# Moving the tensor engine's routing-count matmuls from the end of a pipeline step to inside it

A Trainium2 kernel in raw Bass, reviewed for correctness before it was run.

## The reference

~~~python
import numpy as np
import jax
import jax.numpy as jnp
def _softmax(x, axis=-1):
    return jax.nn.softmax(x, axis=axis)
def _gelu(x):
    return jax.nn.gelu(x, approximate=True)
def _silu(x):
    return jax.nn.silu(x)
def _sigmoid(x):
    return jax.nn.sigmoid(x)
def _layernorm(x, axis=-1, eps=1e-05):
    m = jnp.mean(x, axis=axis, keepdims=True)
    v = jnp.var(x, axis=axis, keepdims=True)
    return (x - m) / jnp.sqrt(v + eps)
def _scatter_add(tgt, idx, src, axis=0):
    return tgt.at[idx].add(src)
def _segment_sum(src, seg, n):
    return jax.ops.segment_sum(src, seg, n)
kernel_name = 'mk_adj_ffn_d1_adj_r2_2e9622'
def setup_inputs(seed: int=0):
    np.random.seed(seed)
    _w = jnp.asarray
    def _rec_inputs():
        import jax
        import jax.numpy as jnp
        _gk = jax.random.key(seed)
        x = -0.0005207 + 1.001 * jax.random.normal(jax.random.fold_in(_gk, 1), (64, 128, 128), jnp.float32)
        _w = (1.0 + jnp.arange(128, dtype=jnp.float32)) ** (-0.5)
        _w = _w / _w.mean()
        _pij = jnp.clip(0.0625 * _w[:, None] * _w[None, :], 0.0, 1.0)
        _a = jax.random.uniform(jax.random.fold_in(_gk, 2), (64, 128, 128)) < _pij
        adj = _a.astype(jnp.int32)
        return (x, adj)
    x, adj = _rec_inputs()
    def _L0_gnn_setup():
        import jax, jax.numpy as jnp
        import numpy as np
        ALPHA = 0.2
        NEG_INF = -9000000000000000.0
        key = jax.random.key(seed)
        k_h, k_adj, k_W, k_a = jax.random.split(key, 4)
        B, N, Din, Dout = (8, 512, 128, 128)
        h = jax.random.normal(k_h, (B, N, Din), dtype=jnp.float32)
        adj = jax.random.randint(k_adj, (B, N, N), 0, 2, dtype=jnp.int32)
        W = jax.random.normal(k_W, (Dout, Din), dtype=jnp.float32) * (1.0 / np.sqrt(Din))
        lim = np.float32(1.414 * np.sqrt(6.0 / (2 * Dout + 1)))
        a = jax.random.uniform(k_a, (2 * Dout, 1), dtype=jnp.float32, minval=-lim, maxval=lim)
        return {'h': h, 'adj': adj, 'W': W, 'a': a}
    _L0_gnn_all = _L0_gnn_setup()
    _L0_gnn_in = {k: v for k, v in _L0_gnn_all.items() if k in ('W', 'a')}
    del _L0_gnn_all
    def _L0_ffn_setup():
        import jax, jax.numpy as jnp
        import numpy as np
        D_MODEL = 128
        N_EXPERTS = 16
        HIDDEN = 256
        SCALE = 0.02
        key = jax.random.key(seed)
        ks = jax.random.split(key, 5)
        x = jax.random.normal(ks[0], (4, 4096, D_MODEL), dtype=jnp.float32)
        gate_w = jax.random.normal(ks[1], (D_MODEL, N_EXPERTS), dtype=jnp.float32) * SCALE
        gate_b = jnp.zeros((N_EXPERTS,), dtype=jnp.float32)
        w1 = jax.random.normal(ks[2], (N_EXPERTS, D_MODEL, HIDDEN), dtype=jnp.float32) * SCALE
        w2 = jax.random.normal(ks[3], (N_EXPERTS, D_MODEL, HIDDEN), dtype=jnp.float32) * SCALE
        w3 = jax.random.normal(ks[4], (N_EXPERTS, HIDDEN, D_MODEL), dtype=jnp.float32) * SCALE
        return {'x': x, 'gate_w': gate_w, 'gate_b': gate_b, 'w1': w1, 'w2': w2, 'w3': w3}
    _L0_ffn_all = _L0_ffn_setup()
    _L0_ffn_in = {k: v for k, v in _L0_ffn_all.items() if k in ('gate_w', 'gate_b', 'w1', 'w2', 'w3')}
    del _L0_ffn_all
    return {'x': x, 'adj': adj, 'L0_gnn_W': _L0_gnn_in['W'], 'L0_gnn_a': _L0_gnn_in['a'], 'L0_ffn_gate_w': _L0_ffn_in['gate_w'], 'L0_ffn_gate_b': _L0_ffn_in['gate_b'], 'L0_ffn_w1': _L0_ffn_in['w1'], 'L0_ffn_w2': _L0_ffn_in['w2'], 'L0_ffn_w3': _L0_ffn_in['w3']}
def reference(x, adj, L0_gnn_W, L0_gnn_a, L0_ffn_gate_w, L0_ffn_gate_b, L0_ffn_w1, L0_ffn_w2, L0_ffn_w3):
    import jax
    import jax.numpy as jnp
    def _L0_gnn_ref(h, adj, W, a):
        import jax, jax.numpy as jnp
        import numpy as np
        ALPHA = 0.2
        NEG_INF = -9000000000000000.0
        Wh = jnp.einsum('bnd,fd->bnf', h, W)
        F_ = Wh.shape[-1]
        a1 = a[:F_, 0]
        a2 = a[F_:, 0]
        src = Wh @ a1
        dst = Wh @ a2
        e = src[:, :, None] + dst[:, None, :]
        e = jnp.where(e > 0, e, ALPHA * e)
        e = jnp.where(adj > 0, e, NEG_INF)
        attention = jax.nn.softmax(e, axis=-1)
        h_prime = jnp.einsum('bij,bjf->bif', attention, Wh)
        return h_prime
    def _L0_ffn_ref(x, gate_w, gate_b, w1, w2, w3):
        import jax, jax.numpy as jnp
        import numpy as np
        D_MODEL = 128
        N_EXPERTS = 16
        HIDDEN = 256
        SCALE = 0.02
        n_experts = w1.shape[0]
        logits = jnp.einsum('bsd,de->bse', x, gate_w) + gate_b
        probs = jax.nn.softmax(logits, axis=-1)
        top_probs, top_idx = jax.lax.top_k(probs, 2)
        top_probs = top_probs / jnp.sum(top_probs, axis=-1, keepdims=True)
        dispatch = jnp.sum(jax.nn.one_hot(top_idx, n_experts, dtype=x.dtype) * top_probs[..., None], axis=-2)
        h1 = jnp.einsum('bsd,edh->bseh', x, w1)
        h2 = jnp.einsum('bsd,edh->bseh', x, w2)
        hidden = jax.nn.silu(h1) * h2
        expert_out = jnp.einsum('bseh,eho->bseo', hidden, w3)
        return jnp.einsum('bseo,bse->bso', expert_out, dispatch)
    x = x + _L0_gnn_ref(_layernorm(x, axis=-1), adj, L0_gnn_W, L0_gnn_a)
    x = x + _L0_ffn_ref(_layernorm(x, axis=-1), L0_ffn_gate_w, L0_ffn_gate_b, L0_ffn_w1, L0_ffn_w2, L0_ffn_w3)
    return x
_drawn_inputs = setup_inputs
def setup_inputs(seed=0):
    import zlib
    import numpy as np
    out = dict(_drawn_inputs(seed))
    spreads = {'L0_ffn_gate_b': (0.0, 0.8)}
    factors = {'L0_ffn_gate_w': 8.0, 'L0_ffn_w1': 8.0, 'L0_ffn_w2': 8.0, 'L0_ffn_w3': 8.0}
    for name, (base, spread) in spreads.items():
        noise = np.random.default_rng([zlib.crc32(name.encode()), seed]).standard_normal(out[name].shape)
        drawn = base * np.exp(spread * noise) if base else spread * noise
        out[name] = jnp.asarray(drawn.astype(out[name].dtype))
    for name, factor in factors.items():
        out[name] = (out[name] * factor).astype(out[name].dtype)
    return out
~~~

## The kernel before

This version passed the check below.

Parts that the change does not touch are left out, as marked.

~~~python
import concourse.bass as bass
from concourse import mybir
from contextlib import ExitStack
F32 = mybir.dt.float32
BF16 = mybir.dt.bfloat16
I32 = mybir.dt.int32
U32 = mybir.dt.uint32
ALU = mybir.AluOpType
ACT = mybir.ActivationFunctionType
AX = mybir.AxisListType
def gat_moe_kernel(nc: bass.Bass, x, adj, gnn_w, gnn_a, gate_w, gate_b, w1, w2, w3, out):
    NG, N, D = x.shape
    P = 128
    assert N == P and D == P
    GG = 4
    NI = NG // GG
    NE = gate_w.shape[1]
    HID = w1.shape[2]
    HC = HID // P
    SLOPE, EPS = 0.2, 1e-5
    MASKED = 9e15 / SLOPE
    QT = 4
    SIZES = (3, 3, 2, 3, 2, 3)
    BG = max(SIZES)
    BT = BG * GG
    NB = len(SIZES)
    assert sum(SIZES) == NI
    EARLY = 4
    RB = 6
    FIRST = [sum(SIZES[:b]) for b in range(NB + 1)]
    NL = 2
    NTA = min((FIRST[EARLY] * GG - NE) // QT, RB) * QT
    NT = -(-(NG + NE - 1) // QT) * QT
    NQA = NTA // QT
    NQ = NT // QT
# ... lines 36 to 38 left out
    DW = GATE + NL
    RBLK = NG + 1
    ZBLK = NE * RBLK
    XROWS = (ZBLK + 1) * P
    NOWHERE = 2 * XROWS
    xs = [nc.dram_tensor(f"sorted_rows{c}", (XROWS, DW), F32, kind="Internal").ap() for c in range(NL)]
    ctx = ExitStack()
    with ctx:
        def sb(name, shape, dt=F32):
            return ctx.enter_context(nc.sbuf_tensor(name, shape, dt))
        def sem(name):
            return ctx.enter_context(nc.semaphore(name))
        R = sb("R", [P, NG, DW])
        W12 = sb("W12", [P, NE * 2 * HID])
        W3 = sb("W3", [P, NE * HC * D])
        LG = sb("LG", [P, NG, NE])
        ROW = sb("ROW", [P, NG], U32)
        EID = sb("EID", [1, NL * NT + 2 * QT], I32)
        BLK = sb("BLK", [1, NL * NT], I32)
        PADS = sb("PADS", [1, NL * NE], I32)
# ... lines 59 to 99 left out
        TABLE_N = (32, 64, 96)
        TABLE_AT = ((384, 448), (128, 192), (256, 352))
        TABLE_FIRST = (0, NTA, NT)
        TE = BT * NE
# ... lines 104 to 124 left out
        bank = [ctx.enter_context(nc.psum_tensor(f"bank{i}", [P, 512], F32)) for i in range(8)]
# ... lines 126 to 160 left out
        def later(n, least):
            return not isinstance(n, int) or n >= least
        def phases(iteration, choose, place, settle, beside):
            for i in range(NI + 4):
                steps = {k: 0 <= i - k < NI for k in range(-1, 5)}
                chosen = [b for b in range(NB) if i == FIRST[b + 1] + 4]
                iteration(i, i % 2, lambda k: steps[k], chosen=chosen[0] if chosen else None)
                beside(i)
                for b in range(NB - 1):
                    if i == FIRST[b + 1] + 4:
                        place(b)
                    if i == FIRST[b + 1] + 5:
                        settle(b)
                    if i == FIRST[b + 1] + 3:
                        choose(b)
            choose(NB - 1)
        def values(engine, table, first, n, most):
            _, got = nc.values_load_multi_w_load_instructions(
                table[0:1, bass.ds(first, n)], engines=(engine,), min_val=0, max_val=most,
                skip_runtime_bounds_check_because="counted over the experts and their rows")
            return list(got)
        def experts(engine, q):
            return values(engine, EID, q * QT, QT, NE - 1)
        def uses(slot):
            return len(range(slot, NQ, RB))
        def list_run(eng, quad, peel=False):
            quad(0, 0, 0, first=True)
            if peel:
                for q in range(1, RB + 1):
                    quad(q, q, 0)
            with eng.Fori(1 if peel else 0, (NQ - 2) // RB) as r:
                for at in range(1, RB + 1):
                    quad(r * RB + at, at, r)
            quad(NQ - 1, 1, (NQ - 2) // RB, last=True)
        x_v = x.rearrange("g n d -> n g d")
        adj_v = adj.rearrange("g n m -> n g m")
        out_rows = out.rearrange("g n d -> (g n) d")
        @block.sync
        def _(sp):
            def load_group(i, par):
                if later(i, 2):
                    sp.wait_ge(mask_ready, i - 1)
                    sp.wait_ge(bn1, i - 1)
                sp.dma_start(R[:, bass.ds(i * GG, GG), D:2 * D], x_v[:, bass.ds(i * GG, GG), :]).then_inc(loaded[par], 16)
                sp.dma_start(adj_t[:, par, :].rearrange("p (g m) -> p g m", g=GG),
                             adj_v[:, bass.ds(i * GG, GG), :]).then_inc(loaded[par], 16)
            w12 = W12[:].rearrange("p (e k h) -> p e k h", e=NE, k=2)
            def load_expert(e):
                for k, w in enumerate((w1, w2)):
                    sp.dma_start(w12[:, bass.ds(e, 1), k, :],
                                 w[bass.ds(e, 1), :, :].rearrange("e d h -> d e h")).then_inc(weights_in, 16)
                sp.dma_start(W3[:, bass.ds(e * (HC * D), HC * D)].rearrange("p (c o) -> p c o", c=HC),
                             w3[bass.ds(e, 1), :, :].rearrange("e (c p) o -> p (e c) o", p=P)).then_inc(weights_in, 16)
            load_group(0, 0)
            sp.dma_start(Wg[:], gnn_w).then_inc(small_in, 16)
            for k in range(2):
                sp.dma_start(a12[:, k:k + 1], gnn_a[k * D:(k + 1) * D, :]).then_inc(small_in, 16)
            sp.dma_start(gw[:], gate_w).then_inc(small_in, 16)
            sp.dma_start(gb[:], gate_b.rearrange("(o e) -> o e", o=1).broadcast_to([P, NE])).then_inc(small_in, 16)
            load_group(1, 1)
            with sp.Fori(0, (NI - 2) // 2) as r:
                c = r * 2
                for odd in range(2):
                    load_group(c + odd + 2, odd)
                    load_expert(c + odd)
            for e in range(NI - 2, NE):
                load_expert(e)
            sp.wait_ge(consts, 2)
            for c in range(NL):
                sp.dma_start(xs[c][ZBLK * P:(ZBLK + 1) * P, :], pad[:]).then_inc(dump_set, 16)
            def load_quad(c, q, slot, nth):
                blocks = values(mybir.EngineType.SP, BLK, q * QT + c * NT, QT, ZBLK)
                if later(nth, 1):
                    sp.wait_ge(sent[slot], (nth + c * uses(slot)) * (16 * QT))
                for k in range(QT):
                    sp.dma_start(rows[:, slot * QT + k, :], xs[c][bass.ds(blocks[k] * P, P), :]).then_inc(xs_in[slot], 16)
            def load_up(q, par):
                for k, e in enumerate(values(mybir.EngineType.SP, EID, q * QT, 2, NE - 1)):
                    if later(q, 2):
                        sp.wait_ge(up_done, q * QT + k - (2 * QT - 1))
                    sp.dma_start(w_t[:, par, k, :], W12[:, bass.ds(e * (2 * HID), 2 * HID)]).then_inc(w_in[par][k], 16)
            def clear_pads(c, first, signal):
                for at in values(mybir.EngineType.SP, PADS, c * NE + first, QT, (NE * RBLK - 1) * P):
                    sp.dma_start(xs[c][bass.ds(at, P), :], pad[:]).then_inc(signal, 16)
            def looped_loads(c):
                with sp.Fori(1, (NQ - 2) // RB) as r:
                    for b in range(RB):
                        load_quad(c, r * RB + (b + 2), (b + 2) % RB, r + (b + 2) // RB)
                        load_up(r * RB + (c * NQ + b + 2), b % 2)
            sp.wait_ge(weights_in, 48 * NE)
            sp.wait_ge(table_ready, 1)
            for q in range(2):
                load_up(q, q)
            sp.wait_ge(dispatched_a, 16 * GG * FIRST[EARLY])
            for q in range(NQA):
                load_quad(0, q, q, 0)
            load_up(2, 0)
            sp.wait_ge(pads_ready, 1)
            for b in range(NE // QT):
                clear_pads(0, b * QT, pad_in[0])
            load_up(3, 1)
            for q in range(4, NQA):
                load_up(q, q % 2)
            sp.wait_ge(table_ready, 2)
            sp.wait_ge(dispatched_b, 16 * (NG - GG * FIRST[EARLY]))
            sp.wait_ge(dump_set, 16 * NL)
            sp.wait_ge(pad_in[0], 16 * NE)
            for q in range(NQA, RB):
                load_quad(0, q, q, 0)
                load_up(q, q % 2)
            for q in (RB, RB + 1):
                load_quad(0, q, q - RB, 1)
                load_up(q, q % 2)
            looped_loads(0)
            sp.wait_ge(table_ready, 3)
            for q in (NQ, NQ + 1):
                load_up(q, q % 2)
            for b in range(NE // QT):
                clear_pads(1, b * QT, pad_in[1])
            sp.wait_ge(pad_in[1], 16 * NE)
            for slot in range(RB):
                sp.wait_ge(sent[slot], 16 * QT * uses(slot))
            for q in range(2):
                load_quad(1, q, q, 0)
            for n in range(RB):
                load_quad(1, n + 2, (n + 2) % RB, (n + 2) // RB)
                load_up(NQ + n + 2, n % 2)
            looped_loads(1)
            for slot in range(RB):
                sp.wait_ge(sent[slot], 2 * 16 * QT * uses(slot))
        @block.tensor
        def _(pe):
            TH, TP, TH2, E, WH, HP, LO, RT = bank
            pe.wait_ge(small_in, 80)
            pe.wait_ge(const_steps, 11)
            pe.wait_ge(setup_v, 1)
            nc.tensor.transpose(TH[:, 0:P], Wg[:], ident[:])
            nc.tensor.matmul(TH[:, P:2 * P], Wg[:], a12b[:, 0, :], start=True, stop=True)
            nc.tensor.matmul(TH[:, 2 * P:3 * P], Wg[:], a12b[:, 1, :], start=True, stop=True).then_inc(setup_p, 1)
            Z = RT[:, 0:BT * NL * NE].rearrange("p (t c e) -> p t c e", c=NL, e=NE)
            nc.tensor.matmul(RT[:], ident[:], h2T[:], start=True, stop=True).then_inc(r_seeded, 1)
            pe.wait_ge(setup_v, 4)
            def turn(dst, src, last):
                for g in range(GG):
                    ins = nc.tensor.transpose(dst[:, g * P:(g + 1) * P], src(g), ident[:])
                ins.then_inc(last, 1)
            def iteration(i, par, has=lambda k: True, chosen=None):
                if has(2):
                    j = i - 2
                    if later(j, 1):
                        pe.wait_ge(probT_ready, j)
                    pe.wait_ge(exp_done, (j + 1) * GG)
                    turn(TP, lambda g: prob[:, par, g * N:(g + 1) * N], prob_turned)
                if has(4):
                    k = i - 4
                    pe.wait_ge(h2T_ready, k + 1)
                    if later(k, 1):
                        pe.wait_ge(logits_ready, k)
                    for g in range(GG):
                        ins = nc.tensor.matmul(LO[:, g * NE:(g + 1) * NE], h2T[:, g * N:(g + 1) * N], gw[:],
                                               start=True, stop=True)
                    ins.then_inc(logits_done, 1)
                if has(2):
                    pe.wait_ge(probT_ready, j + 1)
                    pe.wait_ge(wh_ready, j + 1)
                    if later(j, 1):
                        pe.wait_ge(x2_ready, j)
                    for g in range(GG):
                        ins = nc.tensor.matmul(HP[:, g * D:(g + 1) * D], probT[:, g * N:(g + 1) * N],
                                               Wh[:, par, g * D:(g + 1) * D], start=True, stop=True)
                    ins.then_inc(att_done, 1)
                if has(0):
                    pe.wait_ge(h_ready, i + 1)
                    if later(i, 1):
                        pe.wait_ge(hT_ready, i)
                    turn(TH, lambda g: h[:, par, g * D:(g + 1) * D], h_turned)
                if has(3):
                    k = i - 3
                    pe.wait_ge(h2_ready, k + 1)
                    if later(k, 1):
                        pe.wait_ge(h2T_ready, k)
                    turn(TH2, lambda g: R[:, k * GG + g, 0:D], h2_turned)
                if has(0):
                    pe.wait_ge(hT_ready, i + 1)
                    if later(i, 1):
                        pe.wait_ge(em_ready, i)
                    nc.tensor.matmul(E[:], dst_w[:], hT[:, par, :], start=True, stop=False)
                    for g in range(GG):
                        ins = nc.tensor.matmul(E[:, g * N:(g + 1) * N], hT[:, par, g * N:(g + 1) * N], src_w[:],
                                               start=False, stop=(g == GG - 1))
                    ins.then_inc(e_done, 1)
                    if later(i, 1):
                        pe.wait_ge(wh_ready, i)
                    for g in range(GG):
                        ins = nc.tensor.matmul(WH[:, g * D:(g + 1) * D], hT[:, par, g * N:(g + 1) * N], WgT[:],
                                               start=True, stop=True)
                    ins.then_inc(wh_done, 1)
            def choose(b):
                pass
            def place(b):
                nt = SIZES[b] * GG
                top = max(SIZES[b:]) * GG
                if b == EARLY:
                    pe.wait_ge(table_ready, 1)
                pe.wait_ge(r_chosen, b + 1)
                ins = nc.tensor.matmul(Z[:, 0:nt], before_bf[:], oh[:, 0:nt], start=False, stop=False, skip_group_check=True)
                for t in range(min(nt, top - 1)):
                    n = top - t - 1
                    ins = nc.tensor.matmul(Z[:, t + 1:top], ones_bf[:], oh[:, t:t + 1].broadcast_to([P, n, NL, NE]),
                                           start=False, stop=True, skip_group_check=True)
                ins.then_inc(r_pos, 1)
            def settle(b):
                nt = SIZES[b] * GG
                keep = min(nt, max(SIZES[b + 1:]) * GG) if b < NB - 1 else 1
                pe.wait_ge(r_read, b + 1)
                for t in range(1, nt):
                    n = min(t, keep)
                    nc.tensor.matmul(Z[:, 0:n], ones_bf[:], oh[:, t:t + 1].broadcast_to([P, n, NL, NE]),
                                     start=False, stop=False, skip_group_check=True)
                nc.tensor.matmul(Z[:, 0:keep], rest_bf[:], oh[:, 0:keep], start=False, stop=True,
                                 skip_group_check=True).then_inc(r_fixed, 1)
            def turn_table(l):
                pe.wait_ge(cols_ready, l + 1)
                for m in range(2):
                    at, n = TABLE_AT[l][m], TABLE_N[l]
                    ins = nc.tensor.matmul(RT[:, at:at + n], t_col[:, l, m:m + 1].broadcast_to([P, P]),
                                           ident[:, 0:n], start=(l > 0), stop=True, skip_group_check=True)
                ins.then_inc(cols_turned, 1)
            def beside(i):
                if i == FIRST[EARLY] + 6:
                    turn_table(0)
            phases(iteration, choose, place, settle, beside)
            XP, H, O = bank[0], bank[1:5], bank[5:7]
            pe.wait_ge(weights_in, 48 * NE)
            pe.wait_ge(table_ready, 1)
            def turn_rows(c, q, slot, nth):
                qa = q + c * NQ
                pe.wait_ge(xs_in[slot], (nth + c * uses(slot) + 1) * (16 * QT))
                if c or later(q, 1):
                    pe.wait_ge(xT_ready, qa)
                turn(XP, lambda k: rows[:, slot * QT + k, 0:D], xs_turned)
            def up(c, q, par, k):
                qa = q + c * NQ
                if k < 2:
                    pe.wait_ge(w_in[par][k], (q - par) * 8 + (c * (NQ // 2) + 1) * 16)
                else:
                    pe.wait_ge(w_copied, qa * 2 + (k - 1))
                if k == 0:
                    pe.wait_ge(xT_ready, qa + 1)
                if c or later(q, 1):
                    pe.wait_ge(hid_ready, qa * QT + k - (QT - 1))
                for m in range(2 * HC):
                    ins = nc.tensor.matmul(H[k][:, m * P:(m + 1) * P], w_t[:, par, k, m * P:(m + 1) * P],
                                           xT[:, par, k * P:(k + 1) * P], start=True, stop=True)
                ins.then_inc(up_done, 1)
            def down(c, q, k, e):
                t = q * QT + (c * NT + k)
                pe.wait_ge(hid_ready, t + 1)
                if c or later(q, 1) or k >= 2:
                    pe.wait_ge(row_ready, t - 1)
                for m in range(HC):
                    ins = nc.tensor.matmul(O[k % 2][:, 0:D], hidT[:, k, m * P:(m + 1) * P],
                                           W3[:, bass.ds(e * (HC * D) + m * D, D)], start=(m == 0), stop=(m == HC - 1))
                ins.then_inc(down_done, 1)
            for c in range(NL):
                turn_rows(c, 0, 0, 0)
                def quad(q, at, nth, first=False, last=False):
                    par = at % 2
                    if not first:
                        e_last = experts(mybir.EngineType.PE, q + (c * NQ - 1))[2:]
                    e = experts(mybir.EngineType.PE, q + c * NQ)
                    for k in range(QT):
                        up(c, q, par, k)
                        if first and c == 0 and k == 1:
                            place(NB - 1)
                        if first and c == 0 and k == 2:
                            settle(NB - 1)
                        if k == 1 and not last:
                            turn_rows(c, q + 1, (at + 1) % RB, nth + (at + 1) // RB)
                        if k >= 2:
                            down(c, q, k - 2, e[k - 2])
                        elif not first:
                            down(c, q - 1, k + 2, e_last[k])
                    if last:
                        for k in (2, 3):
                            down(c, q, k, e[k])
                    if c == 0 and isinstance(q, int) and q in (1, 2):
                        turn_table(q)
                list_run(pe, quad, peel=(c == 0))
        @block.scalar
        def _(act):
            TH, TP, TH2, E, WH, HP, LO, RT = bank
            def iteration(i, par, has=lambda k: True, chosen=None):
                if has(2):
                    j = i - 2
                    act.wait_ge(prob_turned, j + 1)
                    if later(j, 1):
                        act.wait_ge(att_done, j)
                    nc.scalar.activation(probT[:], TP[:], ACT.Copy).then_inc(probT_ready, 1)
                if has(3):
                    k = i - 3
                    act.wait_ge(shift_ready, k + 1)
                    for g in range(GG):
                        row = R[:, bass.ds(k * GG + g, 1), :].rearrange("p a d -> p (a d)")
                        ins = nc.scalar.activation(row[:, 0:D], row[:, D:2 * D], ACT.Identity,
                                                   bias=shift[:, 1 - par, g:g + 1],
                                                   scale=rstd[:, 1 - par, GG + g:GG + g + 1])
                    ins.then_inc(h2_ready, 1)
                if chosen is not None:
                    exp_of(chosen)
                if has(0):
                    act.wait_ge(h_turned, i + 1)
                    if later(i, 2):
                        act.wait_ge(wh_done, i - 1)
                    nc.scalar.activation(hT[:, par, :], TH[:], ACT.Copy).then_inc(hT_ready, 1)
                    act.wait_ge(loaded[par], 32 * (i // 2) + 32 if isinstance(i, int) else (i - par) * 16 + 32)
                    if later(i, 2):
                        act.wait_ge(em_ready, i - 1)
                    nc.scalar.activation(mask[:, par, :], adj_t[:, par, :], ACT.Relu, scale=2 * MASKED).then_inc(mask_ready, 1)
                if has(3):
                    act.wait_ge(h2_turned, k + 1)
                    if later(k, 1):
                        act.wait_ge(logits_done, k)
                    nc.scalar.activation(h2T[:], TH2[:], ACT.Copy).then_inc(h2T_ready, 1)
                if has(1):
                    j = i - 1
                    act.wait_ge(max_ready, j + 1)
                    if later(j, 2):
                        act.wait_ge(prob_turned, j - 1)
                        act.wait_ge(inv_ready, j - 1)
                    for g in range(GG):
                        nc.scalar.activation(prob[:, 1 - par, g * N:(g + 1) * N], lr[:, 1 - par, g * N:(g + 1) * N], ACT.Exp,
                                             bias=neg_max[:, 1 - par, g:g + 1],
                                             accum_out=row_sum[:, 1 - par, g:g + 1]).then_inc(exp_done, 1)
                if has(0):
                    act.wait_ge(wh_done, i + 1)
                    if later(i, 2):
                        act.wait_ge(att_done, i - 1)
                    nc.scalar.activation(Wh[:, par, :], WH[:], ACT.Copy).then_inc(wh_ready, 1)
            def exp_of(b):
                nt = SIZES[b] * GG
                act.wait_ge(r_diff, b + 1)
                nc.scalar.activation(r_e[:, 1, 0:nt], r_e[:, 0, 0:nt], ACT.Exp).then_inc(r_exp, 1)
            def choose(b):
                pass
            def place(b):
                pass
            def settle(b):
                pass
            phases(iteration, choose, place, settle, lambda i: None)
            XP, H = bank[0], bank[1:5]
            def copy_rows(c, q, par):
                qa = q + c * NQ
                act.wait_ge(xs_turned, qa + 1)
                if c or later(q, 2):
                    act.wait_ge(up_done, (qa - 1) * QT)
                nc.scalar.activation(xT[:, par, :], XP[:], ACT.Copy).then_inc(xT_ready, 1)
            def silu(t, k):
                act.wait_ge(up_done, t + 1)
                if later(t, 2):
                    act.wait_ge(hid_ready, t - 1)
                nc.scalar.activation(sil[:, k % 2, :], H[k][:, 0:HC * P], ACT.Silu).then_inc(silu_ready, 1)
            def copy_up(k, par, e):
                nc.scalar.activation(w_t[:, par, k, :], W12[:, bass.ds(e * (2 * HID), 2 * HID)], ACT.Copy).then_inc(w_copied, 1)
            def up_experts(q):
                return values(mybir.EngineType.Activation, EID, q * QT + 2, 2, NE - 1)
            act.wait_ge(weights_in, 48 * NE)
            act.wait_ge(table_ready, 1)
            for q in range(2):
                for k, e in zip((2, 3), up_experts(q)):
                    copy_up(k, q, e)
            for c in range(NL):
                copy_rows(c, 0, 0)
                if c == 0:
                    exp_of(NB - 1)
                    nc.scalar.activation(warm[:], ident[:, 0:1], ACT.Silu)
                def quad(q, at, nth, first=False, last=False):
                    par = at % 2
                    ahead = not (last and c == NL - 1)
                    for k in range(QT):
                        silu(q * QT + (c * NT + k), k)
                        if k == 1 and not last:
                            copy_rows(c, q + 1, 1 - par)
                        if k == 1 and ahead:
                            if c == 0 and at == NQA - 2:
                                act.wait_ge(table_ready, 2)
                            if c == 0 and at == RB:
                                act.wait_ge(table_ready, 3)
                            e = up_experts(q + (c * NQ + 2))
                        if k >= 2 and ahead:
                            copy_up(k, par, e[k - 2])
                list_run(act, quad)
        @block.vector
        def _(dve):
            TH, TP, TH2, E, WH, HP, LO, RT = bank
            V = nc.vector
            def carry():
                dve.wait_ge(const_steps, 17)
            def row(i, g):
                return R[:, bass.ds(i * GG + g, 1), D:2 * D].rearrange("p a d -> p (a d)")
            def stats_of(i, batch_par, col, bn):
                for g in range(GG):
                    ins = V.bn_stats(stats[:, batch_par, col + g, :], row(i, g))
                ins.then_inc(bn, 1)
            def aggregate(batch_par, col, ag):
                for g in range(GG):
                    V.bn_aggr(mv[:, batch_par, col + g, :], stats[:, batch_par, col + g, :]).then_inc(ag, 1)
            def normalize(i, dst, col, batch_par):
                for g in range(GG):
                    ins = V.tensor_scalar(dst(g), row(i, g), mv[:, batch_par, col + g, 0:1],
                                          rstd[:, batch_par, col + g:col + g + 1], ALU.subtract, ALU.mult)
                return ins
            def add_eps(i, batch_par, col, ag, var):
                dve.wait_ge(ag, (i + 1) * GG)
                V.tensor_scalar(var_eps[:, batch_par, col:col + GG], mv[:, batch_par, col:col + GG, 1], EPS, None, ALU.add)\
                    .then_inc(var, 1)
            def first_stats(i, par):
                dve.wait_ge(loaded[par], 32 * (i // 2) + 32 if isinstance(i, int) else (i - par) * 16 + 32)
                return i
            def iteration(i, par, has=lambda k: True, chosen=None):
                if has(1):
                    dve.wait_ge(e_done, i)
                    dve.wait_ge(mask_ready, i)
                    if later(i, 2):
                        dve.wait_ge(lr_ready, i - 1)
                    V.scalar_tensor_tensor(em[:], mask[:, 1 - par, :], -MASKED, E[:], ALU.add, ALU.min).then_inc(em_ready, 1)
                if has(0):
                    dve.wait_ge(rstd1_ready, i + 1)
                    if later(i, 2):
                        dve.wait_ge(h_turned, i - 1)
                    normalize(i, lambda g: h[:, par, g * D:(g + 1) * D], 0, 1 - par).then_inc(h_ready, 1)
                if has(1):
                    dve.wait_ge(em_ready, i)
                    if later(i, 3):
                        dve.wait_ge(exp_done, (i - 2) * GG)
                    V.scalar_tensor_tensor(lr[:, 1 - par, :], em[:], SLOPE, em[:], ALU.mult, ALU.max).then_inc(lr_ready, 1)
                if has(3):
                    dve.wait_ge(rstd2_ready, i - 2)
                    V.scalar_tensor_tensor(shift[:, 1 - par, :], mv[:, 1 - par, GG:2 * GG, 0], -1.0,
                                           rstd[:, 1 - par, GG:2 * GG], ALU.mult, ALU.mult).then_inc(shift_ready, 1)
                if has(2):
                    j = i - 2
                    dve.wait_ge(exp_done, (j + 1) * GG)
                    V.reciprocal(row_inv[:], row_sum[:, par, :]).then_inc(inv_ready, 1)
                if has(-1):
# ... lines 606 to 647 left out
            A_STEPS, B_STEPS = 10, 3
# ... lines 649 to 654 left out
            def choose(b):
# ... lines 656 to 660 left out
                for c in range(NL):
                    L = logits if c == 0 else te(r_c)
# ... lines 663 to 672 left out
                V.tensor_tensor(r_e[:, 0, 0:nt], r_m[:, 1, 0:nt], r_m[:, 0, 0:nt], ALU.subtract).then_inc(r_diff, 1)
            def place(b):
                link = chain(b_steps, b * B_STEPS)
                first, nt = FIRST[b] * GG, SIZES[b] * GG
                tiles = bass.ds(first, nt)
                gate = [R[:, tiles, GATE + c:GATE + c + 1].rearrange("p t o -> p (t o)") for c in range(NL)]
                dve.wait_ge(r_exp, b + 1)
                link(V.tensor_scalar(r_e[:, 2, 0:nt], r_e[:, 1, 0:nt], 1.0, None, ALU.add))
                link(V.reciprocal(gate[0], r_e[:, 2, 0:nt]))
                V.tensor_tensor(gate[1], r_e[:, 1, 0:nt], gate[0], ALU.mult)
# ... lines 683 to 690 left out
            def settle(b):
                pass
            step = chain(t_steps, 0)
            def scaled(counts, offset, n):
                step(V.scalar_tensor_tensor(t_n[:, 0, 0:n], counts, 1.0 / P, offset, ALU.mult, ALU.subtract))
            def rounded(dst, n):
                step(V.tensor_scalar(t_n[:, 1, 0:n], t_n[:, 0, 0:n], float(2 ** 23), None, ALU.add))
                return step(V.tensor_scalar(dst, t_n[:, 1, 0:n], float(2 ** 23), 0.0, ALU.subtract, ALU.max))
            def spread(l, n):
# ... lines 700 to 717 left out
            def beside(i):
# ... lines 719 to 727 left out
                if i == NI + 2:
                    step(V.tensor_scalar(t_cut[:], t_s[:, 0, 0:2, :], float(NTA), None, ALU.min))
                    step(V.tensor_tensor(t_used[:], t_cut[:, 1, :], t_cut[:, 0, :], ALU.subtract))
                    step(V.tensor_tensor(t_step[:, 0:NE - 1], t_used[:, 1:NE], t_used[:, 0:NE - 1], ALU.subtract))
                    step(V.tensor_scalar(b_jump[:, 0:NE - 1], t_step[:, 0:NE - 1], float(RBLK), None, ALU.add))
                    step(V.tensor_tensor(b_no[:], tile_no[:], t_used[:, 0:1], ALU.add))
            def count_rows():
                dve.wait_ge(r_fixed, NB)
                V.tensor_copy(PADS[:], RT[0:1, 0:NL * NE]).then_inc(pads_ready, 1)
                scaled(RT[:, 0:NL * NE], e_up[:], NL * NE)
# ... lines 738 to 771 left out
            dve.wait_ge(r_seeded, 1)
            phases(iteration, choose, place, settle, beside)
            place(NB - 1)
            count_rows()
            H, O = bank[1:5], bank[5:7]
# ... lines 777 to 786 left out
            for c in range(NL):
                def quad(q, at, nth, first=False, last=False):
                    t = q * QT + c * NT
                    for k in range(QT):
                        gate_hidden(t + k, k)
                        if k >= 2:
                            add_row(c, t + (k - 2), at % RB, k - 2)
                        elif not first:
                            add_row(c, t + (k - 2), (at - 1) % RB, k + 2)
                        if c == 0 and isinstance(q, int):
# ... lines 797 to 802 left out
        def _(pool):
# ... lines 804 to 833 left out
            pool.wait_ge(const_steps, 15)
            g.tensor_scalar(e_up[:], t_n[:, 0, :], -0.498, None, ALU.add).then_inc(const_steps, 1)
            g.tensor_scalar(e_down[:], t_n[:, 0, :], 0.498, None, ALU.add).then_inc(const_steps, 1)
            def root(var, rstd_done, i, par, col, read):
                pool.wait_ge(var, i + 1)
# ... lines 839 to 841 left out
            def dispatch(t):
# ... lines 843 to 847 left out
                pool.indirect_dma_start(xs[0], bass.IndirectOffsetOnAxis(ap=ROW[:, t:t + 1], axis=0),
                                        R[:, t, :], None).then_inc(dispatched_a if t < FIRST[EARLY] * GG else dispatched_b, 16)
            DISPATCHED = {8: 4, 9: 4, 10: 4, 11: 6, 12: 6, 13: 5, 14: 3, 16: 5, 17: 5}
            t = 0
# ... lines 852 to 859 left out
            def send(c, q, slot, k):
# ... lines 861 to 863 left out
                at = ROW2 if c == 0 else DEST
                pool.indirect_dma_start(to, bass.IndirectOffsetOnAxis(ap=r[:, at:at + 1].bitcast(U32), axis=0), source, None,
                                        bounds_check=most, oob_is_err=False).then_inc(sent[slot], 16)
            for m in range(t, FIRST[EARLY] * GG):
# ... lines 868 to 876 left out
_INS = ['x', 'adj', 'L0_gnn_W', 'L0_gnn_a', 'L0_ffn_gate_w', 'L0_ffn_gate_b', 'L0_ffn_w1', 'L0_ffn_w2', 'L0_ffn_w3']
_OUTS = [((64, 128, 128), 'float32')]
def kernel(**inputs):
# ... lines 880 to 885 left out
    for name in _INS:
        a = _np.ascontiguousarray(inputs[name])
        arrays[f"in_{name}_dram"] = a
        args.append(nc.dram_tensor(f"in_{name}_dram", a.shape, _mybir.dt.from_np(a.dtype), kind="ExternalInput").ap())
    for i, (shape, dtype) in enumerate(_OUTS):
        dt = _mybir.dt.from_np(_np.dtype(dtype))
        args.append(nc.dram_tensor(f"out_{i}_dram", shape, dt, kind="ExternalOutput").ap())
# ... lines 893 to 896 left out
~~~

## The change

The expert-sorting step counts, for each batch of tiles, how many rows precede each row for its expert, using matmuls that accumulate into the `RT` bank. The change issues those matmuls inside the tensor engine's `iteration`, straight after the attention products, through a new `count(b)`. The tensor engine's `place(b)` becomes empty. The positions then reach the vector engine earlier in the step, and the counts fill time in which the tensor engine would otherwise wait for `h_ready`.

~~~diff
--- before.py
+++ after.py
@@ -328,8 +328,10 @@
                     for g in range(GG):
                         ins = nc.tensor.matmul(HP[:, g * D:(g + 1) * D], probT[:, g * N:(g + 1) * N],
                                                Wh[:, par, g * D:(g + 1) * D], start=True, stop=True)
                     ins.then_inc(att_done, 1)
+                if chosen is not None:
+                    count(chosen)
                 if has(0):
                     pe.wait_ge(h_ready, i + 1)
                     if later(i, 1):
                         pe.wait_ge(hT_ready, i)
@@ -357,8 +359,10 @@
                     ins.then_inc(wh_done, 1)
             def choose(b):
                 pass
             def place(b):
+                pass
+            def count(b):
                 nt = SIZES[b] * GG
                 top = max(SIZES[b:]) * GG
                 if b == EARLY:
                     pe.wait_ge(table_ready, 1)
@@ -431,9 +435,9 @@
                     e = experts(mybir.EngineType.PE, q + c * NQ)
                     for k in range(QT):
                         up(c, q, par, k)
                         if first and c == 0 and k == 1:
-                            place(NB - 1)
+                            count(NB - 1)
                         if first and c == 0 and k == 2:
                             settle(NB - 1)
                         if k == 1 and not last:
                             turn_rows(c, q + 1, (at + 1) % RB, nth + (at + 1) // RB)
~~~

## The check

The check is the build for the chip, then a run in the instruction-level simulator with its race detector on. The run must end, and the outputs must be finite and agree with the reference within bounds. The ways it can end:

A. it passes
B. a data race: two accesses to the same memory (SBUF, PSUM or DRAM) that nothing orders, a PSUM bank conflict among them
C. a semaphore race: a wait that different increments can meet, or an increment or clear that is not ordered with a wait and can change what the wait sees
D. deadlock or hang: instructions wait on each other for ever, whether the build finds the cycle, the simulator stops, or the run times out
E. NaN or inf turns up in an output or on the way
F. wrong values: finite, but they differ from the reference by more than the check allows
G. a read of memory that was never written or still holds another tile's data, or an access out of bounds
H. the build refuses the kernel: no space, an operand or instruction that the hardware rules do not allow, or a check of the builder such as low-precision accumulation
I. the chip stops the program with an error

## The review, before the run

**What moves.** `phases` runs, for each `i`, `iteration(i, ...)`, then `beside(i)`, then `place`, `settle` and `choose`. The tensor engine's counts for batch `b` used to run after `beside(i)` at `i == FIRST[b + 1] + 4`. They now run inside `iteration(i)`, so before `beside(i)`. Every other engine keeps its order.

**Trips.** `SIZES = (3, 3, 2, 3, 2, 3)` gives `FIRST = [0, 3, 6, 8, 11, 13, 16]`. Batches 0 to 4 are counted at i = 7, 10, 12, 15 and 17. Batch 5 would need i = 20, but `range(NI + 4)` ends at 19. The explicit `count(NB - 1)` in the first quad covers it, so each batch is still counted once.

**`r_chosen`.** `choose(b)` on the vector engine runs at the end of step FIRST[b+1]+3. It needs logits that the tensor engine issued in that same step. Waiting for it one step later, after the attention matmuls, closes no cycle. The producing line is not shown, but the name and the operand `oh` put it in `choose`.

**`RT` columns 0–383 (`Z`).** `settle(b-1)` still precedes `count(b)` on the tensor engine: settle(3) is at i = 16 and count(4) at 17. `settle` waits for `r_read`, so the vector engine's earlier read of `Z` is finished. `count` still ends with `r_pos`. The attention products and transposes around it use other banks (`HP`, `TH`).

**PSUM accumulation flags.** The matmuls on `Z` keep `start=False` and their relative order, so the written-bits behave as before. Numerics and operand shapes are unchanged.

**`table_ready`, the least trusted place.** `count` carries over this guard:

`if b == EARLY: pe.wait_ge(table_ready, 1)`

It keeps batch 4's matmuls out of the `RT` bank until the first table has been read from it. `EARLY` is 4, so the guard runs at i = FIRST[5]+4 = 17.

The tensor engine's part in that table is in `beside`:

`if i == FIRST[EARLY] + 6: turn_table(0)`

FIRST[4]+6 = 11+6 = 17, the same step.

- Before: `iteration(17)`, then `turn_table(0)`, then `place(4)` with the wait. The transposes came first in the instruction stream.
- After: `iteration(17)` contains `count(4)` with the wait, and `turn_table(0)` follows only in `beside(17)`.

The remaining question is whether `table_ready` can reach 1 without `turn_table(0)`. The increment is in omitted lines. However, SP, ACT and PE all wait for `table_ready >= 1` before reading `EID`, a `[1, ...]` row on partition 0. The table is computed as the columns `t_col`, and `turn_table` is what turns them into rows of `RT` and signals `cols_turned`. Three tables (`TABLE_N`, l = 0, 1, 2) match the three values 1, 2, 3 waited for. So the first increment must follow `cols_turned >= 1`.

That closes a cycle. The tensor engine waits for `table_ready`; its producer waits for `cols_turned`; and that increment lies later in the tensor engine's own in-order stream. The rest then stops: ACT never gets `h2_turned` for group 14, and SP waits for `table_ready` before `load_up`.

Nothing earlier should fail first. Batches 0 to 3 skip the guard, and their moved matmuls keep the waits on `r_chosen` and `r_read`. Dropping the guard would instead expose a bank conflict between `count(4)` and the table reads, but the guard is present.

**Chances.** A 3%, B 2%, C 1%, D 92%, E 0.5%, F 0.5%, G 0.5%, H 0.5%, I 0%.

Forecast: D

## The result

The version deadlocked.

~~~text
DeadlockException: Deadlock detected!
simulate(): machine quiescent with 17 timeline(s) still parked — deadlock:
  core 0 I-175: parked on SemWait { wait: SyncWait { sync_type: semaphore, id: 152, ant_name: Some("table_ready"), wait_mode: sem_ge_imm, wait_value: Some(1), wait_reg: None }, receive_overhead_ns: 0 }
  core 0 I-3074: parked on SemWait { wait: SyncWait { sync_type: semaphore, id: 152, ant_name: Some("table_ready"), wait_mode: sem_ge_imm, wait_value: Some(1), wait_reg: None }, receive_overhead_ns: 12 }
  core 0 I-6515: parked on SemWait { wait: SyncWait { sync_type: semaphore, id: 134, ant_name: Some("h2_turned"), wait_mode: sem_ge_imm, wait_value: Some(15), wait_reg: None }, receive_overhead_ns: 4 }
  core 0 I-8436: parked on SemWait { wait: SyncWait { sync_type: semaphore, id: 151, ant_name: Some("cols_turned"), wait_mode: sem_ge_imm, wait_value: Some(1), wait_reg: None }, receive_overhead_ns: 7 }
  core 0 I-8437: parked on DeviceAcquire { device: Engine { engine: DVE, component: WAIT_STAGE }, role: OTHER, parts: DeviceParts { mask: 65535, mode: 0 } }
  core 0 I-8439: parked on DeviceAcquire { device: Engine { engine: DVE, component: WAIT_STAGE }, role: OTHER, parts: DeviceParts { mask: 65535, mode: 0 } }
  core 0 I-8441: parked on DeviceAcquire { device: Engine { engine: DVE, component: WAIT_STAGE }, role: OTHER, parts: DeviceParts { mask: 65535, mode: 0 } }
  core 0 I-8443: parked on DeviceAcquire { device: Engine { engine: DVE, component: WAIT_STAGE }, role: OTHER, parts: DeviceParts { mask: 65535, mode: 0 } }
  core 0 I-8445: parked on DeviceAcquire { device: Engine { engine: DVE, component: WAIT_STAGE }, role: OTHER, parts: DeviceParts { mask: 65535, mode: 0 } }
  core 0 I-8447: parked on DeviceAcquire { device: Engine { engine: DVE, component: WAIT_STAGE }, role: OTHER, parts: DeviceParts { mask: 65535, mode: 0 } }
  core 0 I-8449: parked on DeviceAcquire { device: Engine { engine: DVE, component: WAIT_STAGE }, role: OTHER, parts: DeviceParts { mask: 65535, mode: 0 } }
  core 0 I-8450: parked on DeviceAcquire { device: Engine { engine: DVE, component: WAIT_STAGE }, role: OTHER, parts: DeviceParts { mask: 65535, mode: 0 } }
  core 0 I-8457: parked on DeviceAcquire { device: Engine { engine: DVE, component: ISSUE_QUEUE }, role: OTHER, parts: DeviceParts { mask: 65535, mode: 0 } }
  core 0 I-9497: parked on SemWait { wait: SyncWait { sync_type: semaphore, id: 170, ant_name: Some("row_ready"), wait_mode: sem_ge_imm, wait_value: Some(1), wait_reg: None }, receive_overhea
~~~

## The repair

A later version passed the same check. Against the failing version:

~~~diff
--- before.py
+++ after.py
@@ -358,20 +358,18 @@
                                                start=True, stop=True)
                     ins.then_inc(wh_done, 1)
             def choose(b):
                 pass
             def place(b):
                 pass
             def count(b):
                 nt = SIZES[b] * GG
                 top = max(SIZES[b:]) * GG
-                if b == EARLY:
-                    pe.wait_ge(table_ready, 1)
                 pe.wait_ge(r_chosen, b + 1)
                 ins = nc.tensor.matmul(Z[:, 0:nt], before_bf[:], oh[:, 0:nt], start=False, stop=False, skip_group_check=True)
                 for t in range(min(nt, top - 1)):
                     n = top - t - 1
                     ins = nc.tensor.matmul(Z[:, t + 1:top], ones_bf[:], oh[:, t:t + 1].broadcast_to([P, n, NL, NE]),
                                            start=False, stop=True, skip_group_check=True)
                 ins.then_inc(r_pos, 1)
             def settle(b):
                 nt = SIZES[b] * GG
~~~

## Why

**The lines.** The change calls `count(chosen)` inside the tensor engine's `iteration`. `phases` runs `iteration(i, ...)` first and `beside(i)` after it. `count` took over a guard from the old `place`:

`if b == EARLY:` / `pe.wait_ge(table_ready, 1)`

`EARLY` is 4 and `FIRST` is [0, 3, 6, 8, 11, 13, 16]. Batch 4 is counted at step FIRST[5]+4 = 17. The first table is turned by `if i == FIRST[EARLY] + 6: turn_table(0)`, and FIRST[4]+6 is also 17.

**Code order.** On the tensor engine, the waiter `pe.wait_ge(table_ready, 1)` now comes first in step 17. The holder, `turn_table(0)` with `ins.then_inc(cols_turned, 1)`, comes later in the same stream. Before the change `place(4)` followed `beside(17)`, so the holder came first.

**The cycle.**
- The tensor engine waits in `count(4)` for `table_ready` to reach 1.
- The vector engine waits for `cols_turned` to reach 1. The message shows I-8436 parked there, with the instructions listed next parked on `engine: DVE`.
- `cols_turned` can rise only after the tensor engine passes its own wait.

The `h2_turned` line fixes the trip. The scalar engine waits with `act.wait_ge(h2_turned, k + 1)`, where k = i - 3. A value of 15 means k = 14 and i = 17. On the tensor engine the transposes into `TH2` for that k follow `count(4)` in `iteration(17)`, so the tensor engine stopped before them. That rules out the later wait for `table_ready` after `phases`.

Two instructions are parked on `table_ready`. By elimination one is the tensor engine in `count(4)`, and the other fits SP before its first `load_up`.

**The repair.** It deletes the two guard lines and nothing else. The tensor engine then passes through `count(4)`, reaches `turn_table(0)`, and raises `cols_turned`.

This is a cure and not a silencing. In the old order the guard kept batch 4's writes to the `RT` bank away from the vector engine's read of a table already turned into it. In the new order that read cannot have begun during `count(4)`, because it waits for a `cols_turned` that lies later on the tensor engine. For that read, program order now does the guard's work. The guard also kept `count(4)` behind any read of the counts in `RT` from which the first table is made. Such a read would lie in the lines left out, and that it is still ordered rests on the repaired version's pass.

The columns do not meet either. `top` is 12 tiles, so `Z` reaches column 12 × 32 = 384, and the first table starts at 384. `turn_table(0)` uses `start=(l > 0)`, which is false, so it clears no written-bits.

The next tensor write to the bank, `settle(4)`, waits for `r_read`. The vector engine must take the table before its `place(4)` reads. Otherwise the version before the change, whose counts waited for the table, should itself have hung. The repaired version passed the check with the race detector on.

The renamed call `count(NB - 1)` in the first quad has nothing to do with the hang, and the repair keeps it, together with the empty `place(b)`. Batches 0 to 3 and 5 never met the guard.

**Not settled.** The line that raises `table_ready` is left out above, so its dependence on `cols_turned` rests on the parked instructions and the passing repair. The message is cut short, and the engine waiting for `row_ready` is not named. Calling `turn_table(0)` before `count(4)` and keeping the guard might also break the cycle; not run.

## On a chip

It would hang on a chip too, because the tensor engine's wait stands ahead of the matmuls that must indirectly satisfy it, and no timing changes that order. This rests on the code and on the inferred dependence of `table_ready` on `cols_turned`; the Trainium skill, page "Debugging Trainium Hangs", lists an unsatisfiable set of semaphore waits among the causes of kernel-level hangs.

## The review in hindsight

The review was right, and the deciding step was working out both trips: the guard at FIRST[5]+4 = 17 and `turn_table(0)` at FIRST[4]+6 = 17. Setting "`iteration(17)`, then `turn_table(0)`, then `place(4)`" beside the new order put the waiter ahead of the holder. It also inferred from `TABLE_N` and the three values of `table_ready` that the first increment must follow `cols_turned`, and it predicted the scalar engine's stop on `h2_turned` for group 14.

One statement was wrong: "Dropping the guard would instead expose a bank conflict between `count(4)` and the table reads". The repair dropped exactly that guard and passed. The sentence carried the guard's old purpose into the new order without checking it. The review's own ordering shows otherwise: `count(4)` now precedes `turn_table(0)`, so no read of that table can be under way when the counts run.

## What to carry to other kernels

When instructions move earlier in an in-order engine's stream, list every wait that moves with them and find what raises each semaphore. If the waited value cannot be reached without an increment whose chain of producers leads back to the same engine at a point now later in its stream, the kernel hangs. Work out the trip numbers of both places, since a clash may occur in only one trip. Then ask afresh what each guard protects, because the new order may already provide it.
